# A change to a kernel

A Trainium2 kernel in Tile. Each change is traced through the code before it is run; then its result is given, and at the end why.

## The inputs

The reference program's inputs, by name, type and shape:

~~~text
x: float32 [64, 64, 256]
cond_1024: float32 [64, 256]
L0_cond_conv_b: float32 [256]
L0_cond_Wp: float32 [256, 128]
L0_cond_bp: float32 [128]
L0_cond_Ws: float32 [256, 64]
L0_cond_bs: float32 [64]
L0_cond_A_log: float32 [64]
L0_cond_dt_log: float32 [64]
L0_cond_Wo: float32 [64, 256]
L0_cond_bo: float32 [256]
L0_attn_query_proj: float32 [16, 16, 256]
L0_attn_key_proj: float32 [16, 16, 256]
L0_attn_value_proj: float32 [16, 64, 256]
L0_attn_output_proj: float32 [256, 16, 64]
L0_cond2_weight: float32 [256, 256]
L0_ffn_norm1_w: float32 [256]
L0_ffn_w1: float32 [1024, 256]
L0_ffn_act_scale: float32 [1]
L0_ffn_act_bias: float32 [1]
L0_ffn_norm2_w: float32 [1024]
L0_ffn_w2: float32 [256, 1024]
L1_cond_Wx: float32 [256, 256]
L1_cond_Wh: float32 [256, 256]
L1_cond_b: float32 [256]
L1_attn_W_in: float32 [256, 1024]
L1_attn_W_conv: float32 [512, 1, 4]
L1_attn_b_conv: float32 [512]
L1_attn_W_xproj: float32 [512, 48]
L1_attn_W_dt: float32 [16, 512]
L1_attn_b_dt: float32 [512]
L1_attn_A_log: float32 [512, 16]
L1_attn_D: float32 [512]
L1_attn_W_out: float32 [512, 256]
L1_cond2_W_router: float32 [8, 512]
L1_cond2_router_bias: float32 [8]
L1_cond2_s_w1: float32 [2, 512, 256]
L1_cond2_s_w3: float32 [2, 512, 256]
L1_cond2_s_w2: float32 [2, 256, 512]
L1_cond2_r_w1: float32 [8, 256, 256]
L1_cond2_r_w2: float32 [8, 256, 256]
L1_ffn_Wg: float32 [8, 256]
L1_ffn_W1: float32 [8, 704, 256]
L1_ffn_W2: float32 [8, 704, 256]
L1_ffn_W3: float32 [8, 256, 704]
~~~

## The kernel

This version passes the check below. Parts that the changes do not touch are left out, as marked.

~~~python
import math
from collections import deque
from contextlib import ExitStack
from itertools import chain, cycle, islice, repeat
from types import SimpleNamespace
import concourse.bass as bass
import concourse.tile as tile
from concourse import mybir
from concourse.bass import ts
from concourse.masks import make_identity
from concourse._compat import with_exitstack
F32 = mybir.dt.float32
# ... lines 13 to 16 left out
AX = mybir.AxisListType
PSUM = bass.MemoryType.PSUM
P = 128
B, L, D = 64, 64, 256
NT = B * L
CH = 512
NCH = NT // CH
KD = D // P
CB = CH // L
NTT = NT // P
EPS = 1e-8
MAGIC = 12582912.0
def setup(ctx, tc, a):
    nc = tc.nc
    g = SimpleNamespace(nc=nc, tc=tc, a=a)
    const = ctx.enter_context(tc.tile_pool(name="const", bufs=1))
# ... lines 33 to 36 left out
    g.ones = const.tile([P, 1], F32, name="one")
    nc.vector.memset(g.ones, 1.0)
    g.condT = const.tile([P, KD, B], F32, name="condT")
    nc.sync.dma_start(g.condT, a["condT"].rearrange("(k p) b -> p k b", p=P))
# ... lines 41 to 46 left out
def banks(g):
    stack = ExitStack()
    g.psum, g.tag = stack.enter_context(g.tc.tile_pool(name="psum", bufs=4, space=PSUM)), None
    return stack.close
def bank(g, shape=(P, CH), dt=F32, tag="ps"):
    tag = g.tag or tag
    return g.psum.tile(list(shape), dt, tag=tag, name=tag)
def column(ap):
    return ap.unsqueeze(1)
def softplus(nc, z, t1, t2):
    nc.scalar.activation(t1, z, AF.Abs)
    nc.scalar.activation(t1, t1, AF.Exp, scale=-1.0)
    nc.vector.tensor_scalar(t2, t1, 1.0, None, ALU.add)
    nc.vector.scalar_tensor_tensor(t1, t2, 1.0, t1, ALU.subtract, ALU.subtract)
# ... lines 61 to 63 left out
def rsqrt(nc, v, r, t):
    nc.scalar.activation(r, v, AF.Sqrt)
    nc.vector.reciprocal(r, r)
    nc.vector.tensor_mul(t, r, r)
    nc.vector.tensor_mul(t, t, v)
    nc.vector.tensor_scalar(t, t, -0.5, 1.5, ALU.mult, ALU.add)
    nc.vector.tensor_mul(r, r, t)
# ... lines 71 to 91 left out
def conditioned_scan(g, keep, loads, between):
    nc, tc, a = g.nc, g.tc, g.a
    N = a["Ws"].shape[1]
    HB = B // 2
    cs = keep.tile([P, HB, L], F32, name="cs")
    with tc.tile_pool(name="cv", bufs=1) as cvp:
        cv = cvp.tile([P, B, P], F32, name="cv")
        with tc.tile_pool(name="toeplitz", bufs=1) as tp:
            T = tp.tile([P, L, P], F32, name="T")
            xl = tp.tile([P, B, P], F32, name="xl")
# ... lines 102 to 109 left out
            for i in range(P // 8):
                ps = bank(g, (P, 8, B), tag=("ps", "acc")[i % 2])
# ... lines 112 to 119 left out
        with tc.tile_pool(name="scan", bufs=1) as sp, tc.tile_pool(name="conv", bufs=2) as cp2:
# ... lines 121 to 126 left out
            nc.vector.tensor_scalar(small[:, 1:2], small[:, 0:1], -1.0, 1.0, ALU.mult, ALU.add)
# ... lines 128 to 130 left out
            for c in range(NCH // 2):
                chunks = (c, c + NCH // 2)
                convs = []
                for h in range(2):
                    conv = cp2.tile([P, KD, CB, L], F32, name=f"conv{h}")
                    for q in range(2):
                        ps = bank(g, (P, 4, KD, L), tag="acc")
                        for j in range(4):
                            nc.tensor.transpose(ps[:, j], cv[:, chunks[h] * CB + q * 4 + j, :], g.ident)
                        nc.scalar.activation(
                            conv[:, 0, ts(q, 4), :], ps[:, :, 0, :], AF.Identity, bias=w.conv_b[:, 0:1]
# ... lines 142 to 146 left out
                for i, (lhs, rhs) in enumerate(((w.Wp[:, :, 0:N], convs), (w.Wp[:, :, N : 2 * N], convs), (w.Ws, xs))):
                    ps = bank(g)
# ... lines 149 to 154 left out
                    f = AF.Tanh if i == 1 else AF.Identity
                    nc.scalar.activation(flat(t), ps, f, bias=w.col[:, i : i + 1])
# ... lines 157 to 161 left out
                nc.vector.scalar_tensor_tensor(flat(sB), flat(sB), dt, flat(sU), ALU.mult, ALU.mult)
                nc.vector.tensor_tensor_scan(flat(t1), flat(dec), flat(sB), 0.0, ALU.mult, ALU.add)
                nc.vector.tensor_mul(cs[:, ts(c, CB), :], t1, sC)
    return cs
def attention_loads(g, pool, raw):
    nc, a = g.nc, g.a
    w = SimpleNamespace()
    w.H, w.K, w.V = 16, 16, 64
    HK, HV = w.H * w.K, w.H * w.V
    w.raw = raw.tile([P, KD, 2 * HK + HV], F32, name="Wraw")
    for src, n0 in ((a["WqT"], 0), (a["WkT"], HK), (a["WvT"], 2 * HK)):
# ... lines 173 to 181 left out
def attention_weights(g, pool, raw, w):
    nc, a = g.nc, g.a
    HK, HV = w.H * w.K, w.H * w.V
    w.Wqkv = pool.tile([P, 2 * HK], F32, name="Wqk")
    w.Wv = pool.tile([P, HV // P, L], F32, name="Wv")
    nb = 2 * HK // P
    w.b = pool.tile([P, nb + HV // P], F32, name="bqkv")
    w.bqk, w.bv = w.b[:, :nb].rearrange("p (a b) -> p a b", a=2), w.b[:, nb:]
    W, Wo, bo = w.raw, w.Wo, w.bo
    ps = bank(g)
# ... lines 192 to 194 left out
    ps = bank(g)
    for k in range(KD):
        nc.tensor.matmul(ps, Wo[:, k, :], W[:, k, : 2 * HK], start=(k == 0), stop=(k == KD - 1))
    evict(nc, 0, w.Wqkv, ps)
    ps = bank(g, (P, HV // P, L))
    for i in range(HV // P):
        for k in range(KD):
            nc.tensor.matmul(ps[:, i, :], W[:, k, 2 * HK + i * P : 2 * HK + (i + 1) * P], Wo[:, k, :L], start=(k == 0), stop=(k == KD - 1))
    evict(nc, 1, w.Wv, ps)
    ps = bank(g)
    for i in range(W.shape[2] // P):
        for k in range(KD):
            nc.tensor.matmul(ps[:, i : i + 1], W[:, k, ts(i, P)], bo[:, k : k + 1], start=(k == 0), stop=(k == KD - 1))
    nc.vector.tensor_copy(w.b, ps[:, : W.shape[2] // P])
    some = raw.tile([P, KD + 1], F32, name="some")
    nc.vector.tensor_scalar(some[:, :KD], bo, 0.0, None, ALU.not_equal)
    nc.vector.tensor_reduce(some[:, KD:], some[:, :KD], AX.X, ALU.add)
    ps = bank(g)
    nc.tensor.matmul(ps[0:1, 0:1], some[:, KD:], g.ones, start=True, stop=True)
    w.any = pool.tile([1, 1], I32, name="any")
    nc.vector.tensor_copy(w.any, ps[0:1, 0:1])
    m8 = pool.tile([P, 8], F32, name="mask8")
    nc.gpsimd.memset(m8, 1.0 / math.sqrt(w.K))
    nc.gpsimd.affine_select(
        out=m8, in_=m8, compare_op=ALU.is_ge, fill=0.0, base=0, pattern=[[-w.K, 8]], channel_multiplier=1
    )
    nc.gpsimd.affine_select(
        out=m8, in_=m8, compare_op=ALU.is_ge, fill=0.0, base=w.K - 1, pattern=[[w.K, 8]], channel_multiplier=-1
    )
    w.mask = pool.tile([P, 4], F32, name="mask")
    for r in range(2):
        nc.vector.tensor_copy(w.mask[ts(r, L), :], m8[ts(r, L), ts(r, 4)])
    w.bq = pool.tile([P, HK // P, 4], F32, name="bq")
    for i in range(HK // P):
        nc.vector.tensor_scalar(w.bq[:, i, :], w.mask, w.bqk[:, 0, i : i + 1], None, ALU.mult)
    return w
def value_weights(g, w, v, out, scale=1.0):
    nc = g.nc
    for i in range(0, w.H // 2, 2):
        ps = bank(g, (P, 2, D), tag="acc")
        for j in range(2):
            for r in range(2):
# ... lines 237 to 264 stand in the diff
    UT = CH // 2
    UB = CB // 2
    NU = NT // CH
    xh = g.xT.rearrange("p k (h t) -> p k h t", h=2)
    half = lambda i: slice(i * L, (i + 1) * L)
    with (
# ... lines 271 to 302 stand in the diff
            ps = [bank(g, (P, 2, 4, L)) for _ in range(2)]
            for hg in range(2):
                for r in range(2):
                    for j in range(2):
                        b = i * 2 + j
                        nc.tensor.matmul(
                            ps[r][half(j), hg], v.k[half(r), hg, h, ts(b, L)], v.q[half(r), hg, h, b], start=True, stop=True
                        )
            for r in range(2):
                m = mx.rearrange("p (hg r i) -> p r hg i", r=2, i=4)[:, r]
                nc.vector.tensor_reduce(m, ps[r], AX.X, ALU.max)
                nc.vector.tensor_tensor(
                    E.rearrange("p (hg r i) n -> p r hg i n", r=2, i=4)[:, r],
                    ps[r],
                    m.unsqueeze(3).to_broadcast([P, 2, 4, L]),
                    ALU.subtract,
                )
            nc.scalar.activation(E, E, AF.Exp)
            z = p2.tile([P, H], F32, name="z")
            nc.vector.tensor_reduce(z, E, AX.X, ALU.add)
            nc.vector.reciprocal(z, z)
            nc.gpsimd.tensor_mul(E, E, z.unsqueeze(2).to_broadcast([P, H, L]))
            return E
        def values(u, v, h, i, E):
            ps = [bank(g, (P, H // 2, L), tag="acc") for _ in range(2)]
            Er = E.rearrange("p (o r) n -> p r o n", r=2)
            s = keys(u, i)
            for r in range(2):
                for j in range(2):
                    nc.tensor.matmul(ps[j][half(r)], s[half(j), half(h)], Er[half(j), r], start=True, stop=True)
            for j in range(2):
                nc.scalar.copy(v.o[:, :, h, ts(i * 2 + j, L)], ps[j])
        def project_out(u, v):
            for k in range(KD):
                ps = bank(g, (P, 2, UT), tag="acc")
                for o in range(H // 2):
                    nc.tensor.matmul(ps, M[:, o, ts(k, P)], v.o[:, o], start=(o == 0), stop=(o == H // 2 - 1))
                x = xh[:, k, :, ts(u, UT)]
                nc.vector.tensor_add(x, x, ps)
        late = []
        def follow():
            u, v, h, i, E = late.pop(0)
# ... lines 345 to 361 stand in the diff
    nc, a = g.nc, g.a
    w = SimpleNamespace()
    w.F = a["ffn0_w1T"].shape[1]
    w.Wc = pool.tile([P, KD, D], F32, name="Wc")
    nc.sync.dma_start(w.Wc, a["cond2_w"].rearrange("(k p) n -> p k n", p=P))
    w.w1 = pool.tile([P, KD, w.F], F32, name="w1")
    nc.sync.dma_start(w.w1, a["ffn0_w1T"].rearrange("(k p) n -> p k n", p=P))
    w.w2 = pool.tile([P, w.F // P, D], F32, name="w2")
    nc.sync.dma_start(w.w2, a["ffn0_w2T"].rearrange("(k p) n -> p k n", p=P))
    w.n1 = pool.tile([P, D], F32, name="n1")
    nc.sync.dma_start(w.n1, a["norm1_w"].partition_broadcast(P))
    w.n2 = pool.tile([P, w.F], F32, name="n2")
    nc.sync.dma_start(w.n2, a["norm2_w"].partition_broadcast(P))
    w.act = pool.tile([P, 2], F32, name="act")
    nc.sync.dma_start(w.act[:, 0:1], a["act_scale"].partition_broadcast(P))
    nc.sync.dma_start(w.act[:, 1:2], a["act_bias"].partition_broadcast(P))
    return w
def ternary(g, pool, w, ones, name):
    nc = g.nc
# ... lines 381 to 395 stand in the diff
    NF = F // P
    T = 2
    TP = T * P
    NP = NT // TP
    BP = TP // L
    with (
        tc.tile_pool(name="f1", bufs=1) as p1,
# ... lines 403 to 427 stand in the diff
                junk = p1.tile([P, n], BF16, name=f"junk{n}")
                nc.scalar.activation(junk, x[:, t, :], AF.Square, accum_out=ss[:, t : t + 1])
            return ss
        def quantized(x, ss, wn, mean, n):
            st = p3.tile([P, 7, T], F32, name=f"st{n}")
            v, rs, t, most, am, sc, back = (st[:, i, :] for i in range(7))
            nc.gpsimd.tensor_scalar(v, ss, 1.0 / n, EPS, ALU.mult, ALU.add)
            nc.scalar.activation(rs, v, AF.Sqrt)
            nc.vector.reciprocal(rs, rs)
            nc.gpsimd.tensor_mul(t, rs, rs)
            nc.gpsimd.tensor_mul(t, t, v)
            nc.gpsimd.tensor_scalar(t, t, -0.5, 1.5, ALU.mult, ALU.add)
            nc.gpsimd.tensor_mul(rs, rs, t)
            nc.gpsimd.tensor_scalar(most, rs, 127.0 / 1e-5, None, ALU.mult)
            nc.vector.tensor_tensor(x, x, wn.unsqueeze(1).to_broadcast([P, T, n]), ALU.mult)
            nc.vector.tensor_reduce(am, x, AX.X, ALU.max, apply_absolute_value=True)
            nc.vector.reciprocal(sc, am)
            nc.vector.scalar_tensor_tensor(sc, sc, 127.0, most, ALU.mult, ALU.min)
            nc.gpsimd.tensor_mul(back, am, rs)
            nc.gpsimd.tensor_scalar(back, back, 1e-5, mean, ALU.max, ALU.mult)
            q = p2.tile([P, T, n], BF16, name=f"q{n}")
            for i in range(T):
                nc.vector.tensor_scalar(x[:, i, :], x[:, i, :], sc[:, i : i + 1], MAGIC, ALU.mult, ALU.add)
            nc.vector.tensor_scalar(q, x, MAGIC, 127.0, ALU.subtract, ALU.min)
            return q, back
        def product(p, v):
            tok = ts(p, TP)
            xs = p2.tile([P, KD, BP, L], F32, name="xs")
            nc.gpsimd.tensor_tensor(
                xs,
                g.xT[:, :, tok].rearrange("p k (b l) -> p k b l", l=L),
                ys[:, :, ts(p, BP)].unsqueeze(3).to_broadcast([P, KD, BP, L]),
                ALU.mult,
# ... lines 461 to 463 left out
            for t in range(T):
                ps = bank(g, (P, 2, D))
                for k in range(KD):
                    nc.tensor.matmul(ps[:, 0, :], xs2[:, k, ts(t, P)], w.Wc[:, k, :], start=(k == 0), stop=(k == KD - 1))
                for j in range(2):
                    b = p * BP + 2 * t + j
                    nc.tensor.matmul(ps[ts(j, L), 1, :], g.ident[:B, b : b + 1].to_broadcast([B, L]), d, start=True, stop=True)
# ... lines 471 to 474 left out
        def quantize_in(p, v):
            v.q1, v.back1 = quantized(v.gm, v.ss1, w.n1, m1, D)
        def turn(p, v):
            pt = bank(g, (P, KD, TP), BF16)
# ... lines 479 to 483 left out
        def up(p, v):
            v.h = p3.tile([P, T, F], F32, name="h")
            for t in range(T):
                for f in range(F // CH):
                    ps = bank(g)
                    for k in range(KD):
                        nc.tensor.matmul(ps, v.qT[:, k, ts(t, P)], w1q[:, k, ts(f, CH)], start=(k == 0), stop=(k == KD - 1))
                    nc.scalar.activation(v.h[:, t, ts(f, CH)], ps, AF.Relu, scale=v.back1[:, t : t + 1])
                h = v.h[:, t, :]
                nc.scalar.activation(h, h, AF.Square)
                nc.vector.tensor_scalar(h, h, w.act[:, 0:1], w.act[:, 1:2], ALU.mult, ALU.add)
            v.ss = square_sums(v.h, F)
        def quantize(p, v):
            v.q2, v.back2 = quantized(v.h, v.ss, w.n2, m2, F)
        def turn_back(p, v):
            v.q2T = p2.tile([P, T, NF, P], BF16, name="q2T")
            for t in range(T):
                pt = bank(g, (P, NF, P), BF16, tag="acc")
# ... lines 502 to 504 left out
        def down(p, v):
            po = bank(g, (P, KD, TP), tag="acc")
            for t in range(T):
                ps = bank(g, tag="acc")
                for f in range(NF):
                    nc.tensor.matmul(ps[:, :D], v.q2T[:, t, f, :], w2q[:, f, :], start=(f == 0), stop=(f == NF - 1))
                o = p2.tile([P, D], F32, name="o")
                nc.scalar.activation(o, ps[:, :D], AF.Copy, scale=v.back2[:, t : t + 1])
# ... lines 513 to 518 left out
        pairs = [SimpleNamespace() for _ in range(NP)]
# ... lines 520 to 534 left out
def rnn(g, w, hs):
    nc = g.nc
    xv = g.xT.rearrange("p k (b t) -> p k b t", t=L)
    TB = CH // B
    def ahead(t0, ps):
        for o in range(KD):
            for half in range(2):
                for k in range(KD):
                    nc.tensor.matmul(
                        ps[o].rearrange("p t b -> p b t")[:, ts(half, B // 2), :],
                        w.Wx[:, k, ts(o, P)],
                        xv[:, k, ts(half, B // 2), t0 : t0 + TB],
                        start=(k == 0 and half == 0),
# ... lines 548 to 551 left out
    banks_ = lambda: [bank(g, (P, TB, B), tag=("ps", "acc")[o]) for o in range(KD)]
    now = banks_()
    for _ in ahead(0, now):
        pass
    for t0 in range(0, L, TB):
        after = banks_()
        pieces = ahead(t0 + TB, after) if t0 + TB < L else iter(())
        for t in range(t0, t0 + TB):
            for k in range(KD):
                prev = hs[:, k, :, t - 1] if t else g.condT[:, k, :]
                for o in range(KD):
                    nc.tensor.matmul(
                        now[o][:, t - t0, :],
# ... lines 565 to 570 left out
            for o in range(KD):
                nc.scalar.activation(hs[:, o, :, t], now[o][:, t - t0, :], AF.Tanh, bias=w.b[:, o : o + 1])
            next(pieces, None)
        now = after
# ... lines 575 to 577 left out
    w.I = a["m_xproj"].shape[0]
    w.S = a["m_A_log"].shape[1]
# ... lines 580 to 598 left out
def mamba(g, w, hs, beside):
    nc, tc = g.nc, g.tc
    NI, S, R = w.NI, w.S, w.R
    W = R + 2 * S
# ... lines 603 to 605 left out
    PI = 2
# ... lines 607 to 611 left out
    nc.vector.tensor_scalar(w.A, w.A, -1.0, None, ALU.mult)
    hs2 = hs.rearrange("p k b t -> p k (b t)")
    seq = lambda t: t.rearrange("p (b l) -> p b l", l=L)
    with (
        tc.tile_pool(name="m1", bufs=1) as p1,
        tc.tile_pool(name="m2", bufs=2) as p2,
        tc.tile_pool(name="m3", bufs=3) as p3,
        tc.tile_pool(name="m5", bufs=5) as p5,
        tc.tile_pool(name="mps", bufs=1, space=PSUM) as pp,
    ):
        tags = cycle(("mp", "yp0", "yp1", "cb"))
        one = lambda: pp.tile([P, CH], F32, tag=next(tags), name="mp")
# ... lines 624 to 627 left out
        rows = 2 * 32 + S
        parts = [p1.tile([rows, CH], BF16, name=f"parts{i}") for i in range(2)]
        for t in parts:
            nc.gpsimd.memset(t, 0.0)
        unit = p1.tile([P, 2], F32, name="unit")
        for i in range(2):
            nc.gpsimd.memset(unit[:, i : i + 1], 1.0 - 2.0 * i)
        pick = p1.tile([rows, S], BF16, name="pick")
# ... lines 636 to 639 left out
        def head(c, v):
# ... lines 641 to 643 left out
            v.dbc = p2.tile([W, CH], F32, name="dbc")
            v.parts = parts[c % 2]
            for i in range(NI):
                ps = one()
# ... lines 648 to 652 left out
                nc.scalar.activation(acc, ps, AF.Identity, bias=w.col[:, 0, i : i + 1], scale=w.taps[:, i, 3:4])
                for s in range(1, 4):
                    to = seq(acc)[:, :, s:]
                    nc.vector.scalar_tensor_tensor(
                        to, seq(ps)[:, :, : L - s], w.taps[:, i, 3 - s : 4 - s], to, ALU.mult, ALU.add
# ... lines 658 to 661 left out
            ps = one()
            for i in range(NI):
                nc.tensor.matmul(ps[:W, :], w.Wxp[:, i, :], v.xc[:, i, :], start=(i == 0), stop=(i == NI - 1))
                if i < NI - 1:
                    yield MID
            nc.scalar.copy(v.dbc, ps[:W, :])
            v.B = tc.dram_tile((S, CH), F32, name=f"B{c}")
            nc.sync.dma_start(v.B, v.dbc[R : R + S, :])
            r = slice(C0, W)
# ... lines 671 to 675 left out
            for i0 in range(0, NI, PI):
# ... lines 677 to 679 left out
                t2 = p1.tile([P, PI, CH], F32, name="t2")
                for i in range(PI):
                    ps = one()
                    nc.tensor.matmul(ps, w.Wdt[:, ts(i0 + i, P)], v.dbc[:R, :], start=True, stop=True)
                    nc.scalar.activation(z[:, i, :], ps, AF.Relu, bias=w.col[:, 1, i0 + i : i0 + i + 1])
                    nc.scalar.activation(u[:, i, :], ps, AF.Abs, bias=w.col[:, 1, i0 + i : i0 + i + 1])
                    yield
                nc.scalar.activation(u, u, AF.Exp, scale=-1.0)
                nc.scalar.activation(t2, u, AF.Identity, bias=unit[:, 0:1])
                for i in range(PI):
                    ps = one()
                    nc.scalar.activation(ps, t2[:, i, :], AF.Identity, bias=unit[:, 1:2])
# ... lines 692 to 698 left out
        def gates(c, v, i0):
            sz = p2.tile([P, PI, CH], F32, name="sz")
            v.sz.append(sz)
            for i in range(PI):
                ps = one()
# ... lines 704 to 712 left out
        def spread_b(v, n):
            t = p2.tile([P, NB, CH], F32, name="Bn")
            nc.sync.dma_start(t, v.B[n : n + NB, :].partition_broadcast(P))
            return t
        def spread_c(v, n):
            t = pp.tile([P, CH], F32, name="cb")
            nc.tensor.matmul(t, pick[:, n : n + 1].to_broadcast([rows, P]), v.parts, start=True, stop=True)
            return t
        def finish(c, v, i0, yT):
            for i in range(PI):
                ps = one()
# ... lines 724 to 726 left out
                nc.vector.scalar_tensor_tensor(y, y, w.col[:, 2, i0 + i : i0 + i + 1], ps, ALU.mult, ALU.add)
                nc.gpsimd.tensor_mul(y, y, v.sz[i0 // PI][:, i, :])
                yield
        def project(c, v):
            nonlocal others
            x = p2.tile([P, KD, CH], F32, name="x")
            nc.sync.dma_start(x, g.x[:, :, ts(c, CH)])
            to = x if c + 1 < NCH else hs2[:, :, :CH]
            yield
            for k in range(KD):
                ps = one()
                for i in range(NI):
                    nc.tensor.matmul(ps, w.Wout[:, i, ts(k, P)], v.xc[:, i, :], start=(i == 0), stop=(i == NI - 1))
                    if i % 2 and i < NI - 1:
                        yield MID
                nc.vector.tensor_add(to[:, k, :], x[:, k, :], ps)
                yield
            nc.sync.dma_start(g.x[:, :, ts(c, CH)], to)
            if c + 1 < NCH:
                for _ in others:
                    pass
                others = beside(c, x)
        vs = [SimpleNamespace() for _ in range(NCH)]
        hbs, decays = {}, {}
        Bn = None
        def inputs(s):
# ... lines 753 to 758 left out
            nc.gpsimd.tensor_mul(hb, vs[c].dx[p], Bn[:, n % NB, :].unsqueeze(1).to_broadcast([P, PI, CH]))
        def decay(s):
# ... lines 761 to 763 left out
            for i in range(PI):
                nc.scalar.activation(
# ... lines 766 to 768 left out
                    scale=w.A[:, p * PI + i, n : n + 1],
                )
        for _ in head(0, vs[0]):
            pass
        tags = repeat("mp")
        AHEAD = 2
# ... lines 775 to 779 left out
        urgent, pieces, others = iter(()), iter(()), iter(())
        mid = None
        for s in range(LAST):
            c, j = divmod(s, STEPS)
            p, n = divmod(j, S)
            now = vs[c]
            if j == 0:
                ahead = head(c + 1, vs[c + 1]) if c + 1 < NCH else iter(())
                pieces = chain(pieces, gates(c, now, 0), islice(ahead, 2 * NI + 1), gates(c, now, PI), ahead)
# ... lines 789 to 834 left out
        for _ in chain(urgent, others):
# ... lines 836 to 844 left out
def top2_masks(g, pool, sel, rank, n, first_rank):
    nc = g.nc
    first = pool.tile([P, n, NE], F32, name="first")
# ... lines 848 to 877 left out
        rows = NE * chunks * CH
# ... lines 879 to 883 left out
def packed(g):
    nc, tc, a = g.nc, g.tc, g.a
    H = a["moe_r1"].shape[1] // NE
# ... lines 887 to 914 left out
class Routing:
# ... lines 916 to 924 left out
        self.before = tile([P, P], BF16, "before")
        self.ones = tile([P, P], BF16, "onesb")
# ... lines 927 to 946 left out
        self.row = tile([P, 2, self.ntt], mybir.dt.int32, "row")
# ... lines 948 to 954 left out
        both = work.tile([P, n, NE], BF16, name="both")
# ... lines 956 to 967 left out
        ps = bank(self.g, (P, n, NE))
        nc.tensor.matmul(ps, self.before, both, start=True, stop=False)
        nc.tensor.matmul(ps, self.ones, front, start=False, stop=True)
        at = work.tile([P, n, NE], F32, name="at")
# ... lines 972 to 1000 left out
    def read(self, out, row, n, sent=None):
# ... lines 1002 to 1019 left out
        for at, n, rows, lo, hi, row in parts:
# ... lines 1021 to 1046 left out
    def counts(self, work):
        nc = self.g.nc
        ps = bank(self.g, (P, NE))
        total = work.tile([P, NE], BF16, name="total")
        nc.vector.tensor_copy(total, self.seen)
        nc.tensor.matmul(ps, self.ones, total, start=True, stop=True)
        n = work.tile([P, NE], F32, name="n_e")
        nc.vector.tensor_copy(n, ps)
        first = work.tile([P, NE], F32, name="first_t")
        nc.gpsimd.iota(first, [[self.reg, NE]], base=0, channel_multiplier=0, allow_small_or_imprecise_dtypes=True)
        return n, first
    def ends(self, work, count, name):
        nc = self.g.nc
        one = work.tile([P, NE], F32, name=f"one{name}")
# ... lines 1061 to 1065 left out
    def early(self, pool):
# ... lines 1067 to 1069 left out
        with self.g.tc.tile_pool(name=f"{self.name}_table0", bufs=1) as work:
            n, first = self.counts(work)
# ... lines 1072 to 1083 left out
    def tiles(self, pool):
        nc = self.g.nc
        ntl = self.ntl - (EARLY if self.taken is not None else 0)
        out = self.tables(pool, ntl + NHT, "tiles")
        with self.g.tc.tile_pool(name=f"{self.name}_table", bufs=1) as work:
# ... lines 1089 to 1091 left out
            unit = work.tile([P, NE, 2, nk], F32, name="unit")
# ... lines 1093 to 1106 left out
            first = col("first_h")
# ... lines 1108 to 1113 left out
def scores(g, work, W, x, bias=None, one=False):
    nc = g.nc
    ps = bank(g)
# ... lines 1117 to 1132 left out
class Experts:
    def __init__(self, g, pools, packed):
        self.g, self.packed = g, packed
        self.p2, self.p3, self.py, self.pw = pools
    def run(self, sections):
# ... lines 1138 to 1153 left out
        def turn(v):
            S = v.S
# ... lines 1156 to 1165 left out
            at = self.p2.tile([P, TR // P], F32, name="at")[:, :S]
# ... lines 1167 to 1191 left out
        tiles = order()
# ... lines 1193 to 1197 left out
        for _ in range(self.AHEAD):
# ... lines 1199 to 1201 left out
        while ahead:
            yield TILE
            now = ahead.popleft()
# ... lines 1205 to 1211 left out
def in_order(tc, ap, engines, most):
    ins, values = tc.nc.values_load_multi_w_load_instructions(
        ap,
        engines=engines,
        min_val=0,
        max_val=most,
# ... lines 1218 to 1222 left out
class Gelu(Experts):
    AHEAD = 4
    def weights(self, v, w):
        self.H = H = self.g.a["moe_r1"].shape[1] // NE
        v.w1 = w[:, : KD * H].rearrange("p (k n) -> p k n", k=KD)
        v.w2 = w[:, KD * H :].rearrange("p (k d) -> p k d", d=D)
    def up(self, v):
        nc = self.g.nc
        n = self.H // P
        ps = bank(self.g, (P, n, TR))[:, :, : v.rows]
        for j in range(n):
            for k in range(KD):
                nc.tensor.matmul(ps[:, j, :], v.w1[:, k, ts(j, P)], v.xT[:, k, :], start=(k == 0), stop=(k == KD - 1))
# ... lines 1236 to 1238 left out
    def parts(self, v, s):
        return [(v.h[:, j, ts(s, P)], v.w2[:, j, :]) for j in range(self.H // P)]
class Swiglu(Experts):
    AHEAD = 2
# ... lines 1243 to 1248 left out
    def up(self, v):
# ... lines 1250 to 1252 left out
        for i in range(full + 1):
            ps = bank(g, (P, 2, TR))[:, :, : v.rows]
# ... lines 1255 to 1277 left out
class Mixture:
    SENDS = {4: (0,), 5: (1,), 6: (2, 3)}
    def __init__(self, g, pool, shared, x):
# ... lines 1281 to 1293 left out
        ps = bank(g)
        for k in range(KD):
            nc.tensor.matmul(ps[:NE, :B], self.Wr[:, KD + k, :], g.condT[:, k, :], start=(k == 0), stop=(k == KD - 1))
        self.cond = pool.tile([NE, B], F32, name="rcond")
        nc.vector.tensor_copy(self.cond, ps[:NE, :B])
# ... lines 1299 to 1301 left out
    def beside(self, c, x, work):
        g = self.g
        pt = yield from scores(g, work, self.Wr[:, :KD, :], x, self.cond[:, ts(c, CB)], one=True)
# ... lines 1305 to 1314 left out
    def choose(self, i, work):
# ... lines 1316 to 1321 left out
        nc.vector.tensor_tensor(sel, s, self.rb.unsqueeze(1).to_broadcast([P, n, NE]), ALU.add)
# ... lines 1323 to 1325 left out
        two = work.tile([P, n, 2], F32, name="two")
        for j in range(2):
            mine = work.tile([P, n, NE], F32, name="mine")
            nc.vector.tensor_mul(mine, s, masks[j])
            nc.vector.tensor_reduce(two[:, :, j], mine, AX.X, ALU.add)
        den = work.tile([P, n], F32, name="den")
        big = work.tile([P, n], F32, name="big")
        nc.vector.tensor_add(den, two[:, :, 0], two[:, :, 1])
        nc.gpsimd.tensor_scalar(big, den, 1e-9, 0.25, ALU.is_gt, ALU.mult)
        nc.gpsimd.tensor_scalar(den, den, 1e-9, None, ALU.add)
        nc.vector.reciprocal(den, den)
        nc.vector.tensor_mul(den, den, big)
        nc.gpsimd.tensor_scalar(big, big, -0.5, 0.125, ALU.mult, ALU.add)
        wide = lambda t: t.unsqueeze(2).to_broadcast([P, n, 2])
        nc.vector.tensor_tensor(two, two, wide(den), ALU.mult)
        nc.vector.tensor_tensor(tags[:, :, WT - D : WT - D + 2], two, wide(big), ALU.add)
        yield
    def send(self, c, work, pool, x=None):
# ... lines 1344 to 1348 left out
        rows = pool.tile([P, TT, RW], F32, name="rows")
        nc.gpsimd.tensor_copy(rows[:, :, D:], self.tags[:, ts(c, TT), :])
        for half in range(2):
            ps = bank(g, (P, 2, D))
            for t in range(2):
                for k in range(KD):
                    nc.tensor.transpose(ps[:, t, ts(k, P)], x[:, k, ts(half * 2 + t, P)], g.ident)
            nc.scalar.copy(rows[:, ts(half, 2), :D], ps)
            yield
        yield from self.routings[c // MLOT].send(c, rows)
    def shared(self, c, x, work):
        g, nc = self.g, self.g.nc
        NS = self.s1.shape[2] // P
        UT = CH // 2
        for u in range(2):
            xu = x[:, :, ts(u, UT)]
            h = work.tile([P, NS, UT], F32, name="sh")
            for w in (self.s1, self.s3):
                for i in range(NS):
                    if i % 2 == 0:
                        ps = bank(g, (P, 2, UT))
                    for k in range(KD):
                        nc.tensor.matmul(ps[:, i % 2, :], w[:, k, ts(i, P)], xu[:, k, :], start=(k == 0), stop=(k == KD - 1))
                    if i % 2:
# ... lines 1373 to 1375 left out
                        else:
                            up = work.tile([P, 2, UT], F32, name="up")
# ... lines 1378 to 1383 left out
            ps = bank(g, (P, 2, D))
# ... lines 1385 to 1391 left out
            to = self.made[c * CH + u * UT : c * CH + (u + 1) * UT, :]
# ... lines 1393 to 1409 left out
class Gate:
# ... lines 1411 to 1417 left out
        self.rows = {}
    LOT = 2
    def chunk(self, c, rows, work, work2):
        g, nc = self.g, self.g.nc
        x = work2.tile([P, KD, CH], F32, name="x2T")
        for k in range(KD):
            ps = bank(g)
# ... lines 1425 to 1430 left out
        self.rows[c] = rows
# ... lines 1432 to 1434 left out
    def lot(self, i, work):
# ... lines 1436 to 1442 left out
        for j in range(2):
            mine = work.tile([P, n, NE], F32, name="mine")
            nc.vector.tensor_mul(mine, s, masks[j])
            nc.vector.tensor_reduce(tags[:, :, WT - D + j], mine, AX.X, ALU.add)
# ... lines 1447 to 1451 left out
def mixtures(g, mix, x, weights, out, last, work, close):
    nc, tc = g.nc, g.tc
    some = lambda pieces, n: deque(islice(pieces, n), 0)
    def tiles_on(tiles, n, *beside):
        at = 0
        for mark in tiles:
# ... lines 1458 to 1461 left out
            for pieces, many in beside:
                some(pieces, int(at * many) - int((at - 1) * many))
    with ExitStack() as ctx:
        pool = lambda name, bufs: ctx.enter_context(tc.tile_pool(name=name, bufs=bufs))
        p1 = pool("e1", 1)
        gate = Gate(g, p1, x)
        first, q2, q3, qy = pool("qw", Gelu.AHEAD + 1), pool("q2", 2), pool("q3", 2), pool("qy", 6)
# ... lines 1469 to 1471 left out
        tiles = Gelu(g, (q2, q3, qy, first), weights[0]).run(
# ... lines 1473 to 1476 left out
        others, shared = mix.rest(last, work, q3), mix.shared(NCH - 1, last, work)
        for _ in range(5):
            some(others, 1)
            some(shared, 3)
        tiles_on(tiles, n - Gelu.AHEAD + 1, (others, 0.6), (shared, 0.8))
        some(others, None)
        some(shared, None)
        tables1.append(moe1.tiles(p1))
        close()
        pw, p2, p3, py = pool("gw", Swiglu.AHEAD + 1), pool("g2", 2), pool("g3", 3), pool("gy", 4)
        pg, close_pg = scoped(tc, "gate", side="right")
        pg2, close_pg2 = scoped(tc, "gate2", side="right", bufs=2)
# ... lines 1489 to 1514 left out
        some(others, None)
        tables2.append(routing.early(p1))
        next(tiles2)
        some(tiles, None)
        others = gates(range(MLOT, NCH))
        some(tiles2, 7)
        tiles_on(tiles2, EARLY - Swiglu.AHEAD, (others, 1))
        some(others, None)
        close_pg2()
        close_pg()
        tables2.append(routing.tiles(p1))
        px, close_px = scoped(tc, "gx", side="right")
# ... lines 1527 to 1532 left out
        some(tiles2, None)
        for c in range(NCH):
# ... lines 1535 to 1537 left out
            for k in range(KD):
                po = bank(g, tag="acc")
# ... lines 1540 to 1552 left out
        close_px()
def scoped(tc, name, side=None, bufs=1):
    stack = ExitStack()
    kw = {"side": side} if side else {}
    return stack.enter_context(tc.tile_pool(name=name, bufs=bufs, **kw)), stack.close
@with_exitstack
def tile_adaln_attn_ffn_d2(ctx: ExitStack, tc: tile.TileContext, a: dict, out: bass.AP):
    g = setup(ctx, tc, a)
    close_banks = banks(g)
    p_fill, close_fill = scoped(tc, "fill")
    p_x, close_x = scoped(tc, "x")
    p_mid, close_mid = scoped(tc, "w_mid")
    p_attn, close_attn = scoped(tc, "w_attn")
    p_raw, close_raw = scoped(tc, "w_raw", side="right")
    w_attn = None
    def loads():
        nonlocal w_attn
        w_scan = scan_weights(g, p_attn)
        w_attn = attention_loads(g, p_attn, p_raw)
        residual(g, p_x)
        g.nc.sync.dma_start(w_attn.Wout, a["WoutT"].rearrange("(k p) n -> p k n", p=P))
        return w_scan
    def fold():
        attention_weights(g, p_attn, p_raw, w_attn)
        close_raw()
    cs = conditioned_scan(g, p_attn, loads, fold)
    w_ffn0 = ffn0_weights(g, p_mid)
# ... lines 1580 to 1588 stand in the diff
    w_mamba = mamba_weights(g, p_mamba)
    p_hs, close_hs = scoped(tc, "hs", side="right")
    hs = p_hs.tile([P, KD, B, L], F32, name="hs")
    rnn(g, w_rnn, hs)
    close_mid()
    close_x()
    mix = Mixture(g, p_mix, p_shared, rows)
    close_banks()
    work, close_work = scoped(tc, "beside", side="right")
    last = mamba(g, w_mamba, hs, lambda c, x: mix.beside(c, x, work))
    close_banks = banks(g)
    def close():
        for one in (close_work, close_hs, close_mamba, close_shared):
            one()
    mixtures(g, mix, rows["ffn1"], weights, out, last, work, close)
    close_banks()
    close_mix()
    close_fill()
def layout(np, i):
    def T(v):
        return np.swapaxes(v, -1, -2)
    x, cond = i["x"], i["cond_1024"]
    pad = np.zeros((L - 1, D), cond.dtype)
    m = {
        "xT": x.reshape(NT, D).T,
        "x_back": x[:, ::-1].transpose(1, 0, 2),
        "cond_pad": np.concatenate([pad, cond[::-1]]),
        "condT": cond.T,
# ... lines 1617 to 1654 left out
def kernel(**inputs):
# ... lines 1656 to 1669 left out
    return _np.ascontiguousarray(r.results[0]["out_dram"].T).reshape(B, L, D)
~~~

## The check

Each version is built for the chip and then run in the instruction-level simulator with its race detector on. The run must end, and the outputs must be finite and agree with the reference within bounds. A version can fail by a data race, a semaphore race, a deadlock, NaN or inf, wrong values, a read of memory that it has not written, or a refusal by the build. The simulator fills memory that was never written with NaN and refuses most reads of bytes that still belong to an earlier tile. Tile gives a tile its slot at its first write; tiles of one tag take their slots in the order in which the code first writes them, while other ready work may be reordered; a deadlock over slots is found when the kernel is built.

## Change 1, to the kernel above

~~~diff
--- before.py
+++ after.py
@@ -237,28 +237,28 @@
                 rows = slice(r * L, (r + 1) * L)
                 nc.tensor.matmul(ps[rows, j, :], v(i + j, rows), w.Wout[rows, i + j, :], start=True, stop=True)
         nc.vector.tensor_scalar(out[:, i : i + 2, :], ps, scale, None, ALU.mult)
-def attention(g, wa, cs):
+def attention(g, wa, cs, beside):
     nc, tc = g.nc, g.tc
+    cs2 = cs.rearrange("p b l -> p (b l)")
+    (some,) = nc.values_load_multi_w_load_instructions(wa.any, min_val=0, max_val=D)[1]
+    with tc.If(some > 0), tc.tile_pool(name="bias", bufs=1) as kp:
+        ones = kp.tile([P, P], F32, name="ones")
+        nc.vector.memset(ones, 1.0)
+        c = kp.tile([P, wa.H // 2, D], F32, name="c")
+        bv = lambda i, r: wa.bv[r, i : i + 1].to_broadcast([L, L])
+        attend(g, wa, cs2, lambda u, i: ones, c, iter([lambda: value_weights(g, wa, bv, c, 1.0 / L)]), [])
     with tc.tile_pool(name="keys", bufs=1) as kp:
         M = kp.tile([P, wa.H // 2, D], F32, name="M")
         rows = kp.tile([P, NT // CH, 2, P], F32, name="keys")
-        cs2 = cs.rearrange("p b l -> p (b l)")
-        def before():
-            value_weights(g, wa, lambda i, r: wa.Wv[r, i, :], M)
+        def keys():
             for i in range(NT // CH // 2):
                 ps = bank(g, (P, 2, 2, P), tag="acc")
                 for j in range(4):
                     nc.tensor.transpose(ps[:, j // 2, j % 2], cs2[:, ts(i * 4 + j, P)], g.ident)
                 evict(nc, 1, rows[:, ts(i, 2)], ps)
-        attend(g, wa, cs2, lambda u, i: rows[:, u, i], M, before)
-        for v in nc.values_load_multi_w_load_instructions(wa.any, min_val=0, max_val=D)[1]:
-            with tc.If(v > 0):
-                ones = kp.tile([P, P], F32, name="ones")
-                nc.vector.memset(ones, 1.0)
-                c = kp.tile([P, wa.H // 2, D], F32, name="c")
-                bv = lambda i, r: wa.bv[r, i : i + 1].to_broadcast([L, L])
-                attend(g, wa, cs2, lambda u, i: ones, c, lambda: value_weights(g, wa, bv, c, 1.0 / L))
-def attend(g, wa, cs2, keys, M, before):
+        first = (lambda: value_weights(g, wa, lambda i, r: wa.Wv[r, i, :], M), keys)
+        attend(g, wa, cs2, lambda u, i: rows[:, u, i], M, chain(first, beside[0]), beside[1])
+def attend(g, wa, cs2, keys, M, beside, last):
     nc, tc = g.nc, g.tc
     H = wa.H
     HK = H * wa.K
@@ -271,32 +271,31 @@
         tc.tile_pool(name="at2", bufs=2) as p2,
         tc.tile_pool(name="at3", bufs=3) as p3,
     ):
-        def project_in(u):
+        def unit():
             v = SimpleNamespace()
             v.q = p2.tile([P, 2, 2, UB, 4, L], F32, name="q")
             v.k = p2.tile([P, 2, 2, UT], F32, name="k")
             v.o = p2.tile([P, H // 2, 2, UT], F32, name="oT")
-            for i in range(2):
-                ps = [bank(g, (P, 2, UT)) for _ in range(2)]
-                for hg in range(2):
-                    for h in range(2):
-                        W = wa.Wqkv[half(h), i * HK + hg * P : i * HK + (hg + 1) * P]
-                        nc.tensor.matmul(ps[h][:, hg, :], W, cs2[half(h), ts(u, UT)], start=True, stop=True)
+            return v
+        def project(u, v, i):
+            ps = [bank(g, (P, 2, UT)) for _ in range(2)]
+            for n in range(2):
                 for h in range(2):
-                    for hg in range(2):
-                        if i:
-                            b = wa.bqk[:, 1, hg : hg + 1]
-                            nc.scalar.activation(v.k[:, hg, h, :], ps[h][:, hg, :], AF.Identity, bias=b)
-                        else:
-                            for j in range(4):
-                                nc.scalar.activation(
-                                    v.q[:, hg, h, :, j, :],
-                                    ps[h][:, hg, :].rearrange("p (b l) -> p b l", l=L),
-                                    AF.Identity,
-                                    bias=wa.bq[:, hg, j : j + 1],
-                                    scale=wa.mask[:, j : j + 1],
-                                )
-            return v
+                    hg = (n + h) % 2
+                    W = wa.Wqkv[half(h), i * HK + hg * P : i * HK + (hg + 1) * P]
+                    nc.tensor.matmul(ps[hg][:, h, :], W, cs2[half(h), ts(u, UT)], start=True, stop=True)
+            for hg in range(2):
+                if i:
+                    nc.scalar.activation(v.k[:, hg], ps[hg], AF.Identity, bias=wa.bqk[:, 1, hg : hg + 1])
+                    continue
+                for j in range(4):
+                    nc.scalar.activation(
+                        v.q[:, hg, :, :, j, :].rearrange("p h b l -> p (h b) l"),
+                        ps[hg].rearrange("p h (b l) -> p (h b) l", l=L),
+                        AF.Identity,
+                        bias=wa.bq[:, hg, j : j + 1],
+                        scale=wa.mask[:, j : j + 1],
+                    )
         def scores(v, h, i):
             E = p3.tile([P, H, L], F32, name="E")
             mx = p2.tile([P, H], F32, name="mx")
@@ -345,17 +344,22 @@
             values(u, v, h, i, E)
             if h and i:
                 project_out(u, v)
-        now = project_in(0)
+        nxt = unit()
+        for i in range(2):
+            project(0, nxt, i)
         for u in range(NU):
+            now, nxt = nxt, unit() if u + 1 < NU else None
             for i in range(2):
                 for h in range(2):
                     late.append((u, now, h, i, scores(now, h, i)))
-                    if not (u or i or h):
-                        before()
-                    if i and h and u + 1 < NU:
-                        now = project_in(u + 1)
+                    for piece in islice(beside, 1):
+                        piece()
+                    if nxt and i != h:
+                        project(u + 1, nxt, i)
                     if len(late) > 2:
                         follow()
+        for piece in chain(beside, last):
+            piece()
         while late:
             follow()
 def ffn0_weights(g, pool):
@@ -381,15 +385,40 @@
     n = w.shape[1] * w.shape[2]
     wq = pool.tile([P, w.shape[1], w.shape[2]], BF16, name=f"{name}q")
     s = pool.tile([P, 2], F32, name=f"{name}s")
-    nc.vector.tensor_reduce(s[:, 0:1], w, AX.XY, ALU.add, apply_absolute_value=True)
-    ps = bank(g)
-    nc.tensor.matmul(ps[:, 0:1], ones, s[:, 0:1], start=True, stop=True)
-    nc.vector.tensor_scalar(s[:, 0:1], ps[:, 0:1], 1.0 / (P * n), 1e-5, ALU.mult, ALU.max)
-    nc.vector.reciprocal(s[:, 1:2], s[:, 0:1])
-    nc.vector.tensor_scalar(w, w, s[:, 1:2], MAGIC, ALU.mult, ALU.add)
-    nc.vector.tensor_scalar(w, w, MAGIC, 1.0, ALU.subtract, ALU.min)
-    nc.vector.tensor_scalar(wq, w, -1.0, None, ALU.max)
-    return wq, s[:, 0:1]
+    def pieces():
+        yield lambda: nc.vector.tensor_reduce(s[:, 0:1], w, AX.XY, ALU.add, apply_absolute_value=True)
+        def mean():
+            ps = bank(g)
+            nc.tensor.matmul(ps[:, 0:1], ones, s[:, 0:1], start=True, stop=True)
+            nc.vector.tensor_scalar(s[:, 0:1], ps[:, 0:1], 1.0 / (P * n), 1e-5, ALU.mult, ALU.max)
+            nc.vector.reciprocal(s[:, 1:2], s[:, 0:1])
+        yield mean
+        yield lambda: nc.vector.tensor_scalar(w, w, s[:, 1:2], MAGIC, ALU.mult, ALU.add)
+        yield lambda: nc.vector.tensor_scalar(w, w, MAGIC, 1.0, ALU.subtract, ALU.min)
+        yield lambda: nc.vector.tensor_scalar(wq, w, -1.0, None, ALU.max)
+        yield lambda: nc.vector.tensor_scalar(s[:, 0:1], s[:, 0:1], 1.0 / 127.0, None, ALU.mult)
+    return wq, s[:, 0:1], pieces()
+def ffn0_prepared(g, pool, w):
+    nc = g.nc
+    ones = pool.tile([P, P], F32, name="ones")
+    nc.gpsimd.memset(ones, 1.0)
+    w.w1q, w.m1, one = ternary(g, pool, w.w1, ones, "w1")
+    w.w2q, w.m2, two = ternary(g, pool, w.w2, ones, "w2")
+    w.ys = ys = pool.tile([P, KD, B], F32, name="ys")
+    ysq = pool.tile([P, KD, B], F32, name="ysq")
+    wsq = pool.tile([P, KD, D], F32, name="wsq")
+    w.d = d = pool.tile([B, D], F32, name="d")
+    d2 = pool.tile([B, 2, D], F32, name="d2")
+    def squares():
+        nc.vector.tensor_scalar(ys, g.condT, 1.0 / math.sqrt(D), None, ALU.mult)
+        nc.vector.tensor_mul(ysq, ys, ys)
+        nc.vector.tensor_mul(wsq, w.Wc, w.Wc)
+    def sums():
+        ps = bank(g)
+        for k in range(KD):
+            nc.tensor.matmul(ps[:B, :D], ysq[:, k, :], wsq[:, k, :], start=(k == 0), stop=(k == KD - 1))
+        nc.vector.tensor_scalar(d2[:, 0, :], ps[:B, :D], EPS, None, ALU.add)
+    return chain(one, two, (squares, sums)), (lambda: rsqrt(nc, d2[:, 0, :], d, d2[:, 1, :]),)
 def ffn0(g, w):
     nc, tc = g.nc, g.tc
     F = w.F
@@ -403,25 +432,7 @@
         tc.tile_pool(name="f2", bufs=2) as p2,
         tc.tile_pool(name="f3", bufs=3) as p3,
     ):
-        ones = p1.tile([P, P], F32, name="ones")
-        nc.gpsimd.memset(ones, 1.0)
-        w1q, m1 = ternary(g, p1, w.w1, ones, "w1")
-        w2q, m2 = ternary(g, p1, w.w2, ones, "w2")
-        for m in (m1, m2):
-            nc.vector.tensor_scalar(m, m, 1.0 / 127.0, None, ALU.mult)
-        ys = p1.tile([P, KD, B], F32, name="ys")
-        nc.vector.tensor_scalar(ys, g.condT, 1.0 / math.sqrt(D), None, ALU.mult)
-        ysq = p1.tile([P, KD, B], F32, name="ysq")
-        nc.vector.tensor_mul(ysq, ys, ys)
-        wsq = p1.tile([P, KD, D], F32, name="wsq")
-        nc.vector.tensor_mul(wsq, w.Wc, w.Wc)
-        ps = bank(g)
-        for k in range(KD):
-            nc.tensor.matmul(ps[:B, :D], ysq[:, k, :], wsq[:, k, :], start=(k == 0), stop=(k == KD - 1))
-        d = p1.tile([B, D], F32, name="d")
-        d2 = p1.tile([B, 2, D], F32, name="d2")
-        nc.vector.tensor_scalar(d2[:, 0, :], ps[:B, :D], EPS, None, ALU.add)
-        rsqrt(nc, d2[:, 0, :], d, d2[:, 1, :])
+        w1q, m1, w2q, m2, ys, d = w.w1q, w.m1, w.w2q, w.m2, w.ys, w.d
         def square_sums(x, n):
             ss = p2.tile([P, T], F32, name=f"ss{n}")
             for t in range(T):
@@ -1580,9 +1591,11 @@
     w_rnn = rnn_weights(g, p_mid)
     rows = regions(g, p_fill)
     weights = packed(g)
-    attention(g, w_attn, cs)
+    p_ffn0, close_ffn0 = scoped(tc, "w_ffn0", side="right")
+    attention(g, w_attn, cs, ffn0_prepared(g, p_ffn0, w_ffn0))
     close_attn()
     ffn0(g, w_ffn0)
+    close_ffn0()
     p_mix, close_mix = scoped(tc, "w_mix", side="right")
     p_shared, close_shared = scoped(tc, "w_shared", side="right")
     p_mamba, close_mamba = scoped(tc, "w_mamba", side="right")
~~~

### Trace

1. The diff, in order.
 - `attention` gains `beside`. The bias branch moves before the keys branch and gets its own pool "bias"; `before` becomes pieces.
 - `attend` takes an iterator `beside` and a tuple `last`.
 - `project_in` splits into `unit` and `project`. The PSUM index changes from `ps[h][:, hg, :]` to `ps[hg][:, h, :]`, the matmul order changes, and the evictions become wider.
 - The unit loop spreads `project` over two trips and runs one piece per trip.
 - `ternary` yields lambdas. `ffn0_prepared` gathers tiles in a new right-side pool "w_ffn0".
 - `ffn0` reads `w.w1q, w.m1, w.w2q, w.m2, w.ys, w.d`.
 - The top level opens and closes that pool.

2. Bias branch. `(some,) = ...[1]` unpacks one value, and `wa.any` is `[1, 1]`, so one value is expected. Its writer is `nc.vector.tensor_copy(w.any, ps[0:1, 0:1])` in `fold`, called before. `ones` and `c` belong to a pool opened inside the If and closed with it. Does running the bias first alter the sum? Both runs only do `nc.vector.tensor_add(x, x, ps)` on `xT`, so the order changes only rounding.

3. Are M and the keys written before they are read? With `chain(first, ...)`, trip (u0,i0,h0) makes one late entry and runs `value_weights` into M. Trip (0,0,1) runs `keys`, which fills all of `rows` over 4 passes. Trip (0,1,0) makes the third entry, and only then does `if len(late) > 2: follow()` call `values`, which reads `keys(u, i)`. `project_out` first runs at the follow of (h=1, i=1), later still. In the bias run `ones` is set before `attend`, and `c` is filled by the first piece. Order holds. Both `beside` arguments are iterators, so `islice(beside, 1)` advances rather than repeats.

4. Slots. `v.q` and `v.k` have 2 buffers. At u=0, `nxt` for unit 1 takes slot 1. At u=1, unit 2's q is first written at (i0,h1) and needs unit 0's q, whose last readers were the scores at u=0, already emitted. `v.o` of unit u is first written in `values`. When unit 2's o is first written, unit 0's last `project_out` has been emitted, because `late` pops in order. E has 3 buffers: two entries wait and the third is made before a pop. No cycle arises from these. At u=7 `nxt` is None and `if nxt and i != h` skips.

5. Does `project` cover both i? `i != h` holds at (0,1) and (1,0), giving i=0 (q) and then i=1 (k). Both are ready before `now, nxt = nxt, ...`. Unit 0 is done ahead of the loop.

6. Eviction shapes. `ps[hg]` is [P, 2, 256] F32, 2048 bytes, one bank. `v.k[:, hg]` is [P, 2, 256]. `v.q[:, hg, :, :, j, :]` is [P, 2, 4, 64] with h step 4·4·64=1024 and b step 256, and 4·256=1024, so `(h b)` merges to 8 steps of 256. The PSUM side becomes [P, 8, 64]. These shapes match, and ScalarE may read PSUM and write SBUF.

7. The matmuls in `project`. The operands are `wa.Wqkv[half(h), ...]` and `cs2[half(h), ...]`, K=64, so h=0 is the row tile at partition 0 and h=1 the row tile at partition 64. The output covers all 128 partitions, hence all four quadrants. By hand, with A=ps[0] and B=ps[1]:
 - n0,h0: hg 0, row tile 0, bank A columns 0-255.
 - n0,h1: hg 1, row tile 64, bank B columns 256-511.
 - n1,h0: hg 1, row tile 0, bank B columns 0-255.
 - n1,h1: hg 0, row tile 64, bank A columns 256-511.
 Before the change `ps[h]` gave each row tile a bank of its own. Now both banks receive both row tiles.

8. Is anything ordering the second and third? They are adjacent on TensorE, use disjoint row groups, and both write bank B in the same quadrants. The Trainium skill's PSUM page says different row tiles may not access one bank at the same time, that software must synchronise them, and that two such writes of one tiling mode into one bank × quadrant raise the collision error; disjoint columns do not help. Its TensorE page says matmuls on distinct row groups run concurrently, starting about 4 ns apart, and complete in program order.

9. Could the alternation save it? The third must follow the first, since both use row tile 0. The second starts just after the first and so is still streaming when the first ends. The third can therefore begin while the second is still writing bank B. Strict completion order between second and third is not a wait for the second's end. Likewise the fourth (row tile 64, bank A) follows the second and is further from the first, so that pair looks safer. The `(n + h) % 2` skew keeps each simultaneous pair apart, yet the hand-over B to B stays open. No wait stands between the two: both are on one engine, within one tile, with disjoint columns, and Tile gives same-engine matmuls only queue order.

10. Compare the other half-row matmuls. `scores` writes `ps[r]` with `v.k[half(r)...]` and `values` writes `ps[j]` with `s[half(j)...]`, a bank per row tile. `value_weights` puts both row tiles in one bank, but its output rows are `rows`, so the quadrants differ. Only `project` mixes row tiles in one bank × quadrant.

11. `start=True` on each: the third clears bank B's bits after the second wrote. Each output is a single closed matmul and none accumulates, so data stays.

12. `ternary` pieces. The order is reduce, mean, reciprocal, scale, round, clamp, then `s[:, 0:1]` times 1/127. The reciprocal reads s before the final scaling. There are 2+6+6+2=16 pieces against 32 trips, so all run; `rsqrt` is in `last`, after `sums` has written `d2[:, 0, :]`. `w.ys` is written in `squares`, `w.d` in `rsqrt`, both before `ffn0`. `w.w1` and `w.w2` were loaded in `ffn0_weights`. Closed by `for piece in chain(beside, last)`.

13. Pools. "w_ffn0" opens on the right after `close_raw()` and closes before "w_mix" opens there. Lines of `packed` and `regions` are left out, so the space total cannot be formed; known small tiles add 512+512+512+2048+1024+2048 bytes, plus the two `s` tiles and the BF16 weights.

14. Weighing. Names, order, slots and shapes hold. What stands out is the second and third matmul of every `project` call, met first at unit 0, in the bias run if it is taken and otherwise in the main one: two row tiles, one bank, all quadrants, nothing between them. The forecast is a PSUM bank conflict reported by the race detector. The doubt is whether the short overlap at the hand-over counts as simultaneous access.

Verdict before the run: it fails with a data race (chance of passing: 22 in 100).

### Result

The version failed with a data race.

~~~text
PsumBankConflict: PSUM bank conflict (core 0): PE WRITE(ps_2496) and the earlier PE WRITE(ps_2496) both use PSUM bank 0, partitions 0-31, and nothing orders them: the earlier instruction is PE instruction #415 and engine PE is only synchronized with PE instructions through #413. PSUM collision: two Tensor Engine matmuls from different row tiles (stationary operands at SBUF partitions 64 and 0, tiling mode 64x128) write the same PSUM bank quadrant (partitions 0-127 and 0-127) without ordering. The PE array runs different row tiles of one tiling mode concurrently; on trn2 this is NRT error 1004 (PSUM_COLLISION) at 4 or more fp32 columns per matmul and silently wrong sums at 1-2 columns.
Prior Instruction I-2498 :  PE Matmult wait:S[PE_49]>=977 out=[dt.float32@ps_2496_set+256:[[512, 128], [1, 256]]] in=[dt.float32@cs_93_set+131072:[[2048, 64], [1, 256]], dt.float32@Wqk_428_set+32896:[[512, 64], [1, 128]]] start_tensor_calc=True stop_tensor_calc=True tile_size=(64, 128) tile_position=(64, 0) 
Current Instruction I-2499 :  PE Matmult out=[dt.float32@ps_2496_set:[[512, 128], [1, 256]]] in=[dt.float32@cs_93_set:[[2048, 64], [1, 256]], dt.float32@Wqk_428_set+128:[[512, 64], [1, 128]]] start_tensor_calc=True stop_tensor_calc=True tile_size=(64, 128) tile_position=(0, 0)  update:S[PE_49]+=3
~~~

## Trying a fix

Steps 7 to 9 found this: I-2498, stationary at partition 64, writes `ps_2496` from column 256; I-2499, at partition 0, writes column 0. These are the second and third matmuls. Each row tile needs its own bank, with evictions following that layout.

~~~diff
--- before.py
+++ after.py
@@ -284,17 +284,18 @@
                     hg = (n + h) % 2
                     W = wa.Wqkv[half(h), i * HK + hg * P : i * HK + (hg + 1) * P]
-                    nc.tensor.matmul(ps[hg][:, h, :], W, cs2[half(h), ts(u, UT)], start=True, stop=True)
-            for hg in range(2):
-                if i:
-                    nc.scalar.activation(v.k[:, hg], ps[hg], AF.Identity, bias=wa.bqk[:, 1, hg : hg + 1])
-                    continue
-                for j in range(4):
-                    nc.scalar.activation(
-                        v.q[:, hg, :, :, j, :].rearrange("p h b l -> p (h b) l"),
-                        ps[hg].rearrange("p h (b l) -> p (h b) l", l=L),
-                        AF.Identity,
-                        bias=wa.bq[:, hg, j : j + 1],
-                        scale=wa.mask[:, j : j + 1],
-                    )
+                    nc.tensor.matmul(ps[h][:, hg, :], W, cs2[half(h), ts(u, UT)], start=True, stop=True)
+            for h in range(2):
+                for hg in range(2):
+                    if i:
+                        nc.scalar.activation(v.k[:, hg, h, :], ps[h][:, hg, :], AF.Identity, bias=wa.bqk[:, 1, hg : hg + 1])
+                        continue
+                    for j in range(4):
+                        nc.scalar.activation(
+                            v.q[:, hg, h, :, j, :],
+                            ps[h][:, hg, :].rearrange("p (b l) -> p b l", l=L),
+                            AF.Identity,
+                            bias=wa.bq[:, hg, j : j + 1],
+                            scale=wa.mask[:, j : j + 1],
+                        )
         def scores(v, h, i):
             E = p3.tile([P, H, L], F32, name="E")
~~~

With `ps[h][:, hg, :]` each bank receives matmuls of one row tile only, and both column halves are still written before any eviction. The evictions return to one per `h` and `hg`, four times as many for `q` through `j`, with no new tile and no extra space. `scores` and `values` already keep a bank per row tile, and `value_weights` uses separate quadrants. The build had passed; a later fault hidden by this one remains the risk. Chance of passing: 88 in 100.

The patched version passed the check.

The pass confirms that one row tile per bank in `project` removes the conflict, and no later fault showed in the check; the patched version was not run on a chip. The patch cures the fault and adds no extra order. The try says that each row tile needs its own bank, which is stricter than the rule: ordering the two row tiles' writes to each bank would also meet it. It gives up the wider evictions: 4 instead of 2 for `v.k` and 16 instead of 8 for `v.q` in each unit. The printed code shows no other place to mend.

## Why change 1 failed

The deciding rule comes from the Trainium skill's PSUM page and the message: different row tiles of one tiling mode may not write one bank quadrant unordered. Before the change, `ps[h][:, hg, :]` in `project_in` protected these lines, because one index chose both the row tile and the bank.

A chip is exposed too: that page reports error 1004 at four or more fp32 columns, and each matmul here writes 256. This kernel on a chip: not run.

The trace in hindsight. The forecast before the run was right. Steps 7 to 9 decided it and hold: step 7 lists the four matmuls by hand, and steps 8 and 9 pick the pair reported. Step 14's doubt, whether the hand-over counts as simultaneous, is settled for the checker. The failing version had already been built, so a refusal for space and a slot cycle found by the build were excluded then. The patched version's pass bears out the order of pieces that steps 3 and 12 recount for the main run. Step 9's safer view of the fourth matmul against the first was not tested alone. Step 1 calls `last` a tuple, but the bias run passes an empty list; nothing here turns on it. Step 2 rests on the left-out lines of `conditioned_scan` that would likely call `fold`, and step 13 likewise on that call for `close_raw()`.

To carry over. When matmuls use only part of the array's rows, list row tile, bank and quadrants in issue order: alternating banks does not separate row tiles of one tiling mode if a quadrant of a bank is later handed from one row tile to another without ordering.
